# A change to a kernel

A Trainium2 kernel in raw Bass. Each change is traced through the code before it is run; then its result is given, and at the end why.

## The inputs

The reference program's inputs, by name, type and shape:

~~~text
x: float32 [8, 64, 512]
ctx_4096: float32 [8, 1601, 512]
L0_xattn_Wq_d: float32 [512, 64]
L0_xattn_W_qk: float32 [64, 512]
L0_xattn_Wkv_d: float32 [512, 32]
L0_xattn_Wv_u: float32 [32, 512]
L0_attn_freqs_cos: float32 [1, 64]
L0_attn_freqs_sin: float32 [1, 64]
L0_attn_wq: float32 [4096, 512]
L0_attn_wk: float32 [1024, 512]
L0_attn_wv: float32 [1024, 512]
L0_attn_wo: float32 [512, 4096]
L0_attn_k_cache: float32 [128, 32, 8, 128]
L0_attn_v_cache: float32 [128, 32, 8, 128]
L0_attn_block_idx: int32 [16]
L0_ffn_w1: float32 [1792, 512]
L0_ffn_mean_w1: float32 [1792, 512]
L0_ffn_w2: float32 [512, 1792]
L0_ffn_mean_w2: float32 [512, 1792]
L0_ffn_w3: float32 [1792, 512]
L0_ffn_mean_w3: float32 [1792, 512]
~~~

## The kernel

This version passes the check below. Parts that the changes do not touch are left out, as marked.

~~~python
from contextlib import ExitStack
import concourse.bass as bass
from concourse import mybir
F32 = mybir.dt.float32
F32R = mybir.dt.float32r
I32 = mybir.dt.int32
ALU = mybir.AluOpType
ACT = mybir.ActivationFunctionType
AX = mybir.AxisListType
P = 128
BANK = 512
BATCH, SEQ, DIM = 8, 64, 512
TOK = BATCH * SEQ
TT = TOK // P
DC = DIM // P
EPS = 1e-5
XH, LQ, LKV, XHD = 16, 64, 32, 32
NCTX = 1601
FULL = NCTX // P
TAIL = NCTX - FULL * P
KT = FULL + 1
XQ = XH * SEQ
QTILES = XQ // P
GROUPS = P // LKV
PER_GROUP = FULL // GROUPS
MAIN = PER_GROUP * P
SHIFT = 3 * LKV
STACK = SHIFT + 1
UW = 64
OW = XHD + 2
XSCALE = float(LKV) ** -0.5
NH, NKV, HD = 32, 8, 128
REP = NH // NKV
BLOCK, NBLK, TOPK = 32, 128, 16
NSEL = TOPK * BLOCK
ST = NSEL // P
KEYS = NSEL + SEQ
HALF = KEYS // 2
GSCALE = float(HD) ** -0.5
INTER = 1792
CH = INTER // P
SLOTS = 3
PASSES = ((0, 0), (0, 1), (1, 0))
WSIZE = INTER * DIM
PIECE = WSIZE // P // BATCH
def wait(eng, sem, count):
    if isinstance(count, int) and count <= 0:
        return
    eng.wait_ge(sem, count)
def stand_alone(eng, core):
    eng.wait_ge(core.first_stage, 1)
class Core:
    def __init__(self, nc, ctx, arg, out):
        self.nc, self.ctx, self.arg, self.out = nc, ctx, arg, out
        self.psum = ctx.enter_context(nc.psum_tensor("psum", [P, 8, BANK], F32))
        self.x = self.sb("x", [P, TT, DIM])
        self.ident = self.sb("ident", [P, P])
        self.rope = self.sb("rope", [P, P])
        self.turn_square = self.sb("turn_square", [P, 1])
        self.abs_sum = self.sb("abs_sum", [P, BATCH, 3])
        self.cache = self.sb("cache", [P, 2, ST, NKV * HD])
        self.cache_in = self.sem("cache_in")
        self.ctx_in = [self.sem(f"ctx_in{i}") for i in range(2)]
        self.first_stage = self.sem("first_stage_reached")
    def sb(self, name, shape, dt=F32, ctx=None):
        return (ctx or self.ctx).enter_context(self.nc.sbuf_tensor(name, shape, dt))
    def sem(self, name, ctx=None):
        return (ctx or self.ctx).enter_context(self.nc.semaphore(name))
class LayerNorm:
    def __init__(self, core, name, ctx, parts=None, exact=None, exact_tokens=0, first_bank=0):
        self.core, self.parts, self.exact, self.exact_tokens, self.first_bank = core, parts, exact, exact_tokens, first_bank
# ... lines 72 to 85 left out
    def turned(self, j):
        return self.core.psum[:, self.first_bank + j, :].rearrange("p (c t) -> p c t", c=DC)
    def normalise(self, dve):
# ... lines 89 to 98 left out
        for j in range(TT):
            dve.tensor_scalar(self.normed[:, j, :], self.core.x[:, j, :], self.mean_var[:, j, 0:1],
                              self.rstd[:, j:j + 1], ALU.subtract, ALU.mult).then_inc(self.s_norm, 1)
    def root(self, act):
        act.wait_ge(self.s_var, 1)
        act.activation(self.rstd[:, :], self.rstd[:, :], ACT.Sqrt).then_inc(self.s_root, 1)
    def turn(self, pe):
        for j in range(TT):
            pe.wait_ge(self.s_norm, j + 1)
            for c in range(DC):
                mm = pe.transpose(self.core.psum[:, self.first_bank + j, c * P:(c + 1) * P],
                                  self.normed[:, j, c * P:(c + 1) * P], self.core.ident[:, :])
            mm.then_inc(self.s_tr, 1)
    def copy_out(self, act):
        for j in range(TT):
            act.wait_ge(self.s_tr, j + 1)
            n = min(P, self.exact_tokens - j * P)
            if n > 0:
                act.activation(self.exact[:, :, j * P:j * P + n], self.turned(j)[:, :, 0:n],
                               ACT.Copy).then_inc(self.s_exact, 1)
            if self.parts:
                act.activation(self.parts[0][:, :, j * P:(j + 1) * P], self.turned(j), ACT.Copy).then_inc(self.s_high, 1)
    def low_parts(self, dve):
        for j in range(TT):
            dve.wait_ge(self.s_tr, j + 1)
            dve.wait_ge(self.s_high, j + 1)
            cols = slice(j * P, (j + 1) * P)
            dve.tensor_tensor(self.parts[1][:, :, cols], self.turned(j), self.parts[0][:, :, cols],
                              ALU.subtract).then_inc(self.s_low, 1)
def load_and_constants(core, w, xn_t):
    nc, arg = core.nc, core.arg
# ... lines 130 to 145 left out
            def _(sp):
                sp.dma_start(core.x[:, :, :], arg["x"].rearrange("b n e -> (b n) e")
                             .rearrange("(j p) e -> p j e", p=P)).then_inc(s_in, 16)
                sp.dma_start(w["wq_d"][:, :, :], arg["Wq_d"].rearrange("(c p) q -> p c q", p=P)).then_inc(s_w, 16)
                qk = arg["W_qk"].rearrange("q (h l) -> q h l", h=XH)
                for r in range(2):
                    sp.dma_start(w["w_qk"][:, :, r, :], qk).then_inc(s_w, 16)
                sp.dma_start(w["wkv_d"][:, :, :], arg["Wkv_d"].rearrange("(c p) l -> p c l", p=P)).then_inc(s_w, 16)
                for b in range(2):
                    load_context(core, w["ctx_t"], sp, b, b)
            @block.scalar
            def _(act):
                for col, src in ((cos_col, arg["cos"]), (sin_col, arg["sin"])):
                    for odd in range(2):
                        act.dma_start(col[odd:P:2, 0:1], src.rearrange("a i -> i a")).then_inc(s_rot, 16)
                act.wait_ge(s_zero, 2)
                for base in (0, UW):
                    act.dma_start(w["wv_u"][base:base + LKV, :, 0:XHD],
                                  arg["Wv_u"].rearrange("l (h d) -> l h d", h=XH)).then_inc(s_w, 16)
                norm.root(act)
                norm.copy_out(act)
            @block.tensor
            def _(pe):
                pe.wait_ge(s_mask, 5)
                norm.turn(pe)
# ... lines 171 to 217 left out
def load_context(core, ctx_t, sp, b, par):
    ctx = core.arg["ctx"]
    sp.dma_start(ctx_t[par][:, :, :],
                 ctx[bass.ds(b, 1)].rearrange("a p c n -> p (a c) n")).then_inc(core.ctx_in[par], 16)
def gather_cache(core, sp, index):
    keys_by_feature = core.cache[:, 0].rearrange("p t c -> p (t c)")
    width = NKV * BLOCK
    for n in range(TOPK):
        blk = sp.value_load(index[0:1, n:n + 1], min_val=0, max_val=NBLK - 1)
        sp.dma_start(keys_by_feature[:, n * width:(n + 1) * width],
                     core.arg["k_cache"][bass.ds(blk, 1)].rearrange("a d c -> (a d) c")).then_inc(core.cache_in, 16)
        rows = slice((n * BLOCK) % P, (n * BLOCK) % P + BLOCK)
        sp.dma_start(core.cache[rows, 1, n * BLOCK // P, :],
                     core.arg["v_cache"][bass.ds(blk, 1)].rearrange("a k h d -> (a k) (h d)")
                     ).then_inc(core.cache_in, 16)
def load_kv_weights(core, kv, sp, g):
    for k, name in enumerate(("wk", "wv")):
        sp.dma_start(kv["by_feature"][:, g, k, :], core.arg[name][g]).then_inc(kv["in"][g], 16)
def load_query_weight(core, qo, sp, g, i):
    sp.dma_start(qo["wq"][:, i, :], core.arg["wq"][bass.ds(g * REP + i, 1)].rearrange("a p c -> (a p) c")
                 ).then_inc(qo["wq_in"][i], 16)
def load_output_weight(core, qo, sp, g, i):
    sp.dma_start(qo["wo"][:, i, :], core.arg["wo"][bass.ds(g * REP + i, 1)].rearrange("a p c -> (a p) c")
                 ).then_inc(qo["wo_in"][i], 16)
def load_ffn_weights(core, ffn, sp, c, par):
    raw, done = ffn["raw"][par], ffn["in"][par]
    for k, pair in enumerate((("w1", "mean_w1"), ("w3", "mean_w3"), ("w2", "mean_w2"))):
        for i, name in enumerate(pair):
            sp.dma_start(raw[:, k, i, :], core.arg[name][c * P:(c + 1) * P, :]).then_inc(done, 16)
def cross_queries(core, w, xn_t):
    nc = core.nc
    with ExitStack() as own:
# ... lines 250 to 255 left out
        qt = w["q_t"]
        with nc.Block() as block:
            @block.tensor
            def _(pe):
                for c in range(DC):
                    mm = pe.matmul(core.psum[0:LQ, 4, :], w["wq_d"][:, c, :], xn_t[:, c, :],
                                   start=(c == 0), stop=(c == DC - 1))
                mm.then_inc(s_cq, 1)
                pe.wait_ge(s_cq_sb, 1)
                for h in range(XH):
                    wait(pe, s_lo, h - 3)
                    wait(pe, s_hi, h - 3)
                    pe.matmul(core.psum[0:2 * LKV, h % 4, :], w["w_qk"][:, h, :, :], cq_t[:, :],
                              start=True, stop=True).then_inc(s_q, 1)
            @block.scalar
            def _(act):
                act.wait_ge(s_cq, 1)
                act.activation(cq_t[:, :], core.psum[0:LQ, 4, :], ACT.Copy).then_inc(s_cq_sb, 1)
                for h in range(XH):
                    act.wait_ge(s_q, h + 1)
                    act.activation(qt[0:2 * LKV, :, h, :],
                                   core.psum[0:2 * LKV, h % 4, :].rearrange("p (b n) -> p b n", b=BATCH),
                                   ACT.Copy).then_inc(s_hi, 1)
            @block.vector
            def _(dve):
                for h in range(XH):
                    dve.wait_ge(s_hi, h + 1)
                    dve.tensor_tensor(qt[2 * LKV:SHIFT, :, h, :],
                                      core.psum[0:LKV, h % 4, :].rearrange("p (b n) -> p b n", b=BATCH),
                                      qt[0:LKV, :, h, :],
                                      ALU.subtract).then_inc(s_lo, 1)
                dve.wait_ge(s_lo, XH)
PREP = [("compress", 0), ("natural", 0)] + [("stack", k) for k in range(4)]
PREP_SLOT = [0, 2, 8, 9, 10, 11]
PREP_ON_ACT = [kind == "compress" or kind == "stack" and t % 2 == 0 for kind, t in PREP]
PREP_BANK = [(7, 2)[n % 2] for n in range(len(PREP))]
ACT_PREPS = sum(PREP_ON_ACT)
DVE_PREPS = len(PREP) - ACT_PREPS
PIECES = 4
PIECE_KEYS = (402, 400, 400, 400)
PIECE_AT = (0, 402, 802, 1202)
assert sum(PIECE_KEYS) == NCTX + 1
MAXIMA = PIECES * QTILES
MAX_SLOT = [i * (KT - 1) // MAXIMA for i in range(MAXIMA)]
ABS_SLOT = 11
MIX_BANKS = (3, 6)
MAX_BANKS = (0, 1, 3)
def score_bank(b, t):
    return 0 if isinstance(b, int) and b == BATCH - 1 and t % 2 == 1 else 4
def stack_tiles(k):
    return [t for t in range(4 * k, min(4 * k + 4, KT))]
def rows_of(t):
    return P if t < FULL else TAIL
def cross_attention(core, w, own):
    nc, arg, psum = core.nc, core.arg, core.psum
# ... lines 311 to 315 left out
    probs = [core.sb(f"probs{i}", [P, XQ], ctx=own) for i in range(2)]
# ... lines 317 to 350 left out
    def prep_out_wait(eng, b, n):
        wait(eng, s_pact, ACT_PREPS * b + sum(PREP_ON_ACT[:n]))
        wait(eng, s_pdve, DVE_PREPS * b + n - sum(PREP_ON_ACT[:n]))
    steps_static = [(-2, None, None, 0), (-1, None, 0, 1), (0, 0, 1, 2), (1, 1, 2, 3)]
    steps_end = [(6, 6, 7, None), (7, 7, None, None)]
    def run(eng, step):
        for s, back, lead, prep in steps_static:
            step(back, lead, prep, s % 2, s // 2)
        with eng.Fori(1, (BATCH - 2) // 2) as j:
            step(2 * j, 2 * j + 1, 2 * j + 2, 0, j)
            step(2 * j + 1, 2 * j + 2, 2 * j + 3, 1, j)
        for s, back, lead, prep in steps_end:
            step(back, lead, prep, s % 2, s // 2)
    with nc.Block() as block:
        @block.sync
        def _(sp):
            def load_pieces(b):
                wait(sp, s_abs, 3 * b)
                for k, pair in enumerate(wnames):
                    for i, n in enumerate(pair):
                        sp.dma_start(w_raw[:, k, i, :], flat[n][:, bass.ds(b * PIECE, PIECE)]).then_inc(s_raw, 16)
            def load(b, par):
                wait(sp, s_prep, len(PREP) * (b - 2) + 1)
                load_context(core, ctx_t, sp, b, par)
                load_pieces(b)
# ... lines 376 to 385 left out
        def _(pool):
            def place_queries(b, par):
                wait(pool, s_sb, KT * (b - 1))
                pool.tensor_copy(q_now[par][0:SHIFT, :].rearrange("p (h n) -> p h n", h=XH),
                                 q_t[:, bass.ds(b, 1), :, :].rearrange("p a h n -> p (a h) n")
                                 ).then_inc(s_qnow, 1)
            def step(back, lead, prep, par, pair):
                if prep is None:
                    return
# ... lines 395 to 406 left out
                pool.wait_ge(s_part, 3 * prep + 1)
                pool.tensor_tensor(c_stack[:, :, LKV:2 * LKV], c_stage[:, :, :], hi, ALU.subtract).then_inc(s_part, 1)
                pool.tensor_copy(c_stack[:, :, 2 * LKV:SHIFT], hi).then_inc(s_part, 1)
                stand_alone(pool, core)
                pool.wait_ge(s_raw, 96 * (prep + 1))
                for k in range(3):
                    pool.tensor_tensor(w_raw[:, k, 0, :], w_raw[:, k, 0, :], w_raw[:, k, 1, :],
                                       ALU.subtract).then_inc(s_diff, 1)
                if back is not None:
                    stand_alone(pool, core)
# ... lines 417 to 423 left out
        def _(pe):
            def prep_item(b, par, n):
                kind, t = PREP[n]
                bank = PREP_BANK[n]
                prep_out_wait(pe, b, n if n == 0 or kind in ("compress", "natural") else n - 1)
                if kind == "compress":
                    pe.wait_ge(s_ctx[par], 8 * b + (16 if par == 0 else 8))
                    for c in range(DC):
                        for g in range(GROUPS):
# ... lines 433 to 449 left out
            def max_scores(b, par, i):
# ... lines 451 to 459 left out
                pe.matmul(psum[:, MAX_BANKS[i % len(MAX_BANKS)], 0:width], q_now[par][0:SHIFT, qt * P:(qt + 1) * P],
                          c_t[0:SHIFT, par, PIECE_AT[piece]:PIECE_AT[piece] + width],
                          start=True, stop=True).then_inc(s_sa, 1)
            def turn_max(b):
                pe.wait_ge(s_neg, b + 1)
                for qt in range(QTILES):
                    mm = pe.transpose(psum[0:STACK, qt // 4, (qt % 4) * P:(qt % 4 + 1) * P], max_row[:, qt, :],
                                      core.ident[:, :])
                mm.then_inc(s_mt, 1)
            def scores(b, par, t):
                alone = isinstance(b, int) and b == BATCH - 1
                wait(pe, s_exp, KT * b + t - (1 if alone and t else 0))
                bank = score_bank(b, t)
                if t == 0:
                    pe.wait_ge(s_shift, b + 1)
                lhs = c_t[0:STACK, par, t * P:t * P + rows_of(t)]
                for half in range(2):
                    mm = pe.matmul(psum[0:rows_of(t), bank + half, :], lhs,
                                   q_now[par][0:STACK, half * BANK:(half + 1) * BANK], start=True, stop=True)
                mm.then_inc(s_sb, 1)
            def values(b, par, t):
                pe.wait_ge(s_exp, KT * b + t + 1)
                if t == 0:
                    pe.wait_ge(s_cnat, b + 1)
                    wait(pe, s_mix, b)
                for half in range(2):
                    mm = pe.matmul(psum[half * UW:(half + 1) * UW, 6, :], c_nat[0:rows_of(t), par, t, :],
                                   probs[t % 2][0:rows_of(t), half * BANK:(half + 1) * BANK],
                                   start=(t == 0), stop=(t == KT - 1))
                mm.then_inc(s_pv, 1)
            def mix(b, par):
                stand_alone(pe, core)
                pe.wait_ge(s_u, b + 1)
                for h in range(XH):
                    base = UW * (h // 8)
                    cols = slice((h % 8) * SEQ, (h % 8 + 1) * SEQ)
                    mm = pe.matmul(psum[par * SEQ:(par + 1) * SEQ, MIX_BANKS[h // 8], (h % 8) * OW:(h % 8 + 1) * OW],
                                   u_t[base:base + LKV + 1, cols], w["wv_u"][base:base + LKV + 1, h, :],
                                   start=True, stop=True)
                mm.then_inc(s_o, 1)
            def step(back, lead, prep, par, pair):
                for slot in range(KT):
                    if back is not None:
                        scores(back, par, slot)
                    preps = [n for n, at in enumerate(PREP_SLOT) if at == slot and prep is not None]
                    maxima = [i for i, at in enumerate(MAX_SLOT) if at == slot and lead is not None]
                    for k in range(max(len(preps), len(maxima))):
                        if k < len(maxima):
# ... lines 508 to 516 left out
                if back is not None:
                    mix(back, par)
            run(pe, step)
        def prep_out(eng, on_act, b, par, n):
            kind, t = PREP[n]
            bank = PREP_BANK[n]
            done = s_pact if on_act else s_pdve
            def copy(dst, src):
                return eng.activation(dst, src, ACT.Copy) if on_act else eng.tensor_copy(dst, src)
            eng.wait_ge(s_prep, len(PREP) * b + n + 1)
            if kind == "compress":
                copy(c_parts[:, 0:MAIN], psum[:, bank, 0:MAIN])
                copy(c_parts[0:LKV, MAIN:MAIN + TAIL], psum[0:LKV, bank, MAIN:MAIN + TAIL]).then_inc(done, 1)
            elif kind == "natural":
# ... lines 531 to 533 left out
                copy(c_stage[0:TAIL, FULL, :], psum[0:TAIL, bank, MAIN:MAIN + LKV]).then_inc(done, 1)
            else:
                tiles = stack_tiles(t)
                width = sum(rows_of(x) for x in tiles)
# ... lines 538 to 540 left out
        def _(act):
            def step(back, lead, prep, par, pair):
                for slot in range(KT):
                    if back is not None:
                        rows = rows_of(slot)
                        act.wait_ge(s_sb, KT * back + slot + 1)
                        wait(act, s_pv, KT * back + (slot - 1 if slot else 0))
                        act.activation(probs[slot % 2][0:rows, :].rearrange("p (a n) -> p a n", a=2),
                                       psum[0:rows, score_bank(back, slot):score_bank(back, slot) + 2, :],
                                       ACT.Exp, scale=XSCALE).then_inc(s_exp, 1)
                    if prep is not None:
                        for n, at in enumerate(PREP_SLOT):
                            if at == slot and PREP_ON_ACT[n]:
                                prep_out(act, True, prep, par, n)
                if lead is not None:
                    act.wait_ge(s_mt, lead + 1)
                    act.activation(q_now[1 - par][SHIFT:STACK, :].rearrange("p (a n) -> p a n", a=2),
                                   psum[SHIFT:STACK, 0:2, :], ACT.Copy).then_inc(s_shift, 1)
            run(act, step)
        @block.vector
        def _(dve):
            def take_max(b, i):
                qt, piece = divmod(i, PIECES)
                width = PIECE_KEYS[piece] - (piece == PIECES - 1)
                dve.wait_ge(s_sa, MAXIMA * b + i + 1)
                if i == 0:
                    wait(dve, s_neg, b)
                dve.tensor_reduce(max_part[:, qt, piece:piece + 1], psum[:, MAX_BANKS[i % len(MAX_BANKS)], 0:width],
                                  AX.X, ALU.max).then_inc(s_max, 1)
            def abs_sum(b, k):
                dve.wait_ge(s_diff, 3 * b + k + 1)
                dve.tensor_reduce(core.abs_sum[:, bass.ds(b, 1), k], w_raw[:, k, 0, :], AX.X, ALU.add,
                                  apply_absolute_value=True).then_inc(s_abs, 1)
            def step(back, lead, prep, par, pair):
                for slot in range(KT):
                    preps = [n for n, at in enumerate(PREP_SLOT)
                             if at == slot and prep is not None and not PREP_ON_ACT[n]]
                    maxima = [i for i, at in enumerate(MAX_SLOT) if at == slot and lead is not None]
                    for k in range(max(len(preps), len(maxima), 1)):
                        if k < len(maxima):
                            take_max(lead, maxima[k])
                        if k < len(preps):
                            prep_out(dve, False, prep, par, preps[k])
                        if k == 0 and slot == ABS_SLOT and prep is not None:
                            abs_sum(prep, 0)
                            abs_sum(prep, 1)
                if lead is not None:
                    dve.wait_ge(s_max, MAXIMA * (lead + 1))
                    wait(dve, s_mt, lead)
                    dve.tensor_reduce(max_row[:, :, SHIFT], max_part[:, :, :], AX.X, ALU.max,
                                      negate=True).then_inc(s_neg, 1)
                if prep is not None:
                    abs_sum(prep, 2)
                if back is not None:
                    dve.wait_ge(s_pv, KT * (back + 1))
                    wait(dve, s_o, back)
                    dve.tensor_copy(u_t[:, :], psum[:, 6, :]).then_inc(s_u, 1)
                    half_rows = slice(par * SEQ, (par + 1) * SEQ)
                    out = [psum[half_rows, bank, 0:8 * OW].rearrange("p (h w) -> p h w", h=8) for bank in MIX_BANKS]
                    dve.wait_ge(s_o, back + 1)
# ... lines 601 to 605 left out
                    for a in range(2):
                        mm = dve.tensor_tensor(mixed_v[:, 8 * a:8 * a + 8, :], out[a][:, :, 0:XHD],
                                               rden[half_rows, 8 * a:8 * a + 8].unsqueeze(2).to_broadcast(
                                                   [SEQ, 8, XHD]), ALU.mult)
                    mm.then_inc(s_mix, 1)
                    dve.wait_ge(s_mix, back + 1)
                    row = core.x[half_rows, bass.ds(pair, 1), :].rearrange("p a e -> p (a e)")
                    dve.tensor_tensor(row, row, mixed_v.rearrange("p h d -> p (h d)"), ALU.add).then_inc(s_x, 1)
            run(dve, step)
            dve.wait_ge(s_x, BATCH)
def rotated_keys(core, own, norm, kv, qo, xe, k_high, k_low, v_new):
    nc, arg, psum = core.nc, core.arg, core.psum
# ... lines 618 to 627 left out
    def new_key_bank(g):
        return g % 2
    def new_value_bank(g):
        return 3 + g % 2
    def selected_bank(g):
        return (7, 2)[g % 2]
    def selected_keys(g):
        return slice(g * KEYS, g * KEYS + NSEL)
    def new_keys(g):
        return slice(g * KEYS + NSEL, (g + 1) * KEYS)
    with nc.Block() as block:
        @block.sync
        def _(sp):
            for g in range(NKV):
                load_kv_weights(core, kv, sp, g)
            for i in range(REP):
                load_query_weight(core, qo, sp, 0, i)
                load_output_weight(core, qo, sp, 0, i)
        @block.tensor
        def _(pe):
            def rotate_back(g):
                wait(pe, s_lo, g - 1)
                pe.matmul(psum[:, selected_bank(g), :].rearrange("p (n k) -> p n k", n=TOPK), core.rope[:, :],
                          selected[:, :, g, :], start=True, stop=True).then_inc(s_back, 1)
            def new_token(g):
                pe.wait_ge(s_w[g], 32)
                wait(pe, s_nlo, g - 1)
                for c in range(DC):
                    mm = pe.matmul(psum[:, new_key_bank(g), 0:SEQ], kv_t[:, g, 0, c * P:(c + 1) * P], xe[:, c, :],
                                   start=(c == 0), stop=(c == DC - 1))
                mm.then_inc(s_new, 1)
# ... lines 659 to 661 left out
                for c in range(DC):
                    mm = pe.matmul(psum[0:SEQ, new_value_bank(g), 0:P], xe[:, c, :], kv_t[:, g, 1, c * P:(c + 1) * P],
                                   start=(c == 0), stop=(c == DC - 1))
                mm.then_inc(s_vnew, 1)
# ... lines 666 to 671 left out
                new_token(g)
                if g + 2 < NKV:
                    rotate_back(g + 2)
        @block.scalar
        def _(act):
            def high(g):
                act.wait_ge(s_back, g + 1)
                act.activation(k_high[:, selected_keys(g)], psum[:, selected_bank(g), :], ACT.Copy,
                               scale=GSCALE).then_inc(s_hi, 1)
            norm.root(act)
            for g in range(2):
                high(g)
            norm.copy_out(act)
            for g in range(NKV):
                act.wait_ge(s_new, g + 1)
                act.activation(k_high[:, new_keys(g)], psum[:, new_key_bank(g), 0:SEQ], ACT.Copy,
                               scale=core.turn_square[:, 0:1]).then_inc(s_nhi, 1)
                act.wait_ge(s_vnew, g + 1)
                for rows in (slice(0, SEQ), slice(SEQ, 2 * SEQ)):
                    copied = act.activation(v_new[rows, g, :], psum[0:SEQ, new_value_bank(g), 0:P], ACT.Copy)
                copied.then_inc(s_vsb, 1)
                if g + 2 < NKV:
                    high(g + 2)
        @block.vector
        def _(dve):
            def low(g):
                dve.wait_ge(s_hi, g + 1)
                dve.scalar_tensor_tensor(out=k_low[:, selected_keys(g)], in0=psum[:, selected_bank(g), :], scalar=GSCALE,
                                         in1=k_high[:, selected_keys(g)], op0=ALU.mult,
                                         op1=ALU.subtract).then_inc(s_lo, 1)
            norm.normalise(dve)
            for g in range(2):
                low(g)
            norm.low_parts(dve)
            for g in range(NKV):
                dve.wait_ge(s_nhi, g + 1)
                dve.scalar_tensor_tensor(out=k_low[:, new_keys(g)], in0=psum[:, new_key_bank(g), 0:SEQ],
                                         scalar=core.turn_square[:, 0:1], in1=k_high[:, new_keys(g)], op0=ALU.mult,
                                         op1=ALU.subtract).then_inc(s_nlo, 1)
                if g + 2 < NKV:
                    low(g + 2)
            dve.wait_ge(s_lo, NKV)
            dve.wait_ge(s_nlo, NKV)
QUERY_PARTS = ((range(0, 3), range(3, 4), range(4, 5), range(5, 3 * DC)),
               (range(0, 2), range(2, 3), range(3, 4), range(4, 3 * DC)))
def turn_bank(qt):
    return 4 + qt % 2
def grouped_attention(core, own, qo, ffn, xh, xl, k_high, k_low, v_sel, v_new):
    nc, arg, psum = core.nc, core.arg, core.psum
    wq_nat, wo_nat, wq_in, wo_in = qo["wq"], qo["wo"], qo["wq_in"], qo["wo_in"]
    wq_t = [core.sb(f"wq_t_{s}", [P, DC, HD], F32R, ctx=own) for s in ("high", "low")]
    wo_t = [core.sb(f"wo_t_{s}", [P, REP, DIM], F32R, ctx=own) for s in ("high", "low")]
    q_t = [core.sb(f"query_t_{s}", [P, TOK], F32R, ctx=own) for s in ("high", "low")]
    value = [core.sb(f"value_{s}", [P, ST + 1, HD], F32R, ctx=own) for s in ("high", "low")]
    probs = core.sb("head_probs", [P, TT, KEYS], ctx=own)
    probs_t = [core.sb("probs_t_high", [P, ST + 1, TOK], F32R, ctx=own),
               core.sb("probs_t_low", [P, ST, TOK], F32R, ctx=own)]
    mixed_t = [core.sb(f"mixed_t_{s}", [P, REP, TOK], F32R, ctx=own) for s in ("high", "low")]
    neg_max = core.sb("neg_max", [P, TT], ctx=own)
    den = core.sb("den", [P, TT], ctx=own)
    rden = core.sb("inverse_den", [P, TT], ctx=own)
    names = {
        "wqh": "query_weight_high_done", "wql": "query_weight_low_done", "woh": "output_weight_high_done",
        "wol": "output_weight_low_done", "xo": "output_tile_added", "q": "queries_done", "qh": "queries_high_done", "ql": "queries_low_done",
        "s": "head_scores_done", "max": "head_max_done", "exp": "head_probs_done", "rd": "head_den_inverted",
        "norm": "head_probs_scaled", "pt": "head_probs_turned", "th": "turned_high_done", "tl": "turned_low_done",
        "tailh": "tail_high_done", "taill": "tail_low_done", "vh": "value_high_done", "vl": "value_low_done", "pv": "head_mix_done",
        "ah": "mix_high_done", "al": "mix_low_done", "o": "output_tile_done",
    }
    s = {k: core.sem(v, own) for k, v in names.items()}
    def has_weight(g, i):
        return not isinstance(g, int) or REP * g + i < NH - 2
    def run(eng, head):
        for i in range(REP):
            head(0, i, True, i > 0, True)
        with eng.Fori(1, NKV - 1) as g:
            for i in range(REP):
                head(g, i, True, True, True)
        for i in range(REP):
            head(NKV - 1, i, True, True, i < REP - 1)
        head(NKV, 0, False, True, False)
    with nc.Block() as block:
        @block.sync
        def _(sp):
            load_ffn_weights(core, ffn, sp, 0, 0)
            with sp.Fori(1, NKV) as g:
                for i in range(REP):
                    wait(sp, s["wql"], REP * (g - 1) + i + 1)
                    load_query_weight(core, qo, sp, g, i)
                    stand_alone(sp, core)
                    wait(sp, s["wol"], REP * (g - 1) + i + 1)
                    load_output_weight(core, qo, sp, g, i)
        @block.tensor
        def _(pe):
            def queries(products):
                for k in products:
                    (a, b), c = PASSES[k // DC], k % DC
                    mm = pe.matmul(psum[:, 7, :], wq_t[a][:, c, :], (xh, xl)[b][:, c, :],
                                   start=(k == 0), stop=(k == 3 * DC - 1))
                if products[-1] == 3 * DC - 1:
                    mm.then_inc(s["q"], 1)
            def score(g, n, qt):
                wait(pe, s["exp"], TT * n + qt - 1)
                if qt == 0:
                    pe.wait_ge(s["ql"], n + 1)
                for half in range(2):
                    bank = 2 * (qt % 2) + half
                    keys = bass.ds(g * KEYS + half * HALF, HALF)
                    for step, (a, b) in enumerate(PASSES):
                        mm = pe.matmul(psum[:, bank, 0:HALF], q_t[a][:, qt * P:(qt + 1) * P],
                                       (k_high, k_low)[b][:, keys], start=(step == 0), stop=(step == 2))
                mm.then_inc(s["s"], 1)
            def turn_probs(g, i, qt):
                last = REP * g + i - 1
                bank = psum[:, turn_bank(qt), :]
                pe.wait_ge(s["norm"], TT * last + qt + 1)
                wait(pe, s["tl"], TT * last + qt - 1)
                if i == 1 and qt < 2:
                    wait(pe, s["xo"], TT * (g - 1) + qt + 3)
                if qt == 0:
                    wait(pe, s["al"], last)
                for t in range(ST):
                    pe.transpose(bank[:, t * P:(t + 1) * P], probs[:, qt, t * P:(t + 1) * P], core.ident[:, :])
                pe.transpose(psum[0:SEQ, 6, qt * P:(qt + 1) * P], probs[:, qt, NSEL:KEYS],
                             core.ident[:, :]).then_inc(s["pt"], 1)
            def mix(last):
                pe.wait_ge(s["taill"], last + 1)
                pe.wait_ge(s["vl"], 2 * ((last // REP) + 1) if isinstance(last, int) else vl_at[0])
                for step, (a, b) in enumerate(PASSES):
                    for t in range(ST):
                        pe.matmul(psum[:, 6, :], value[a][:, t, :], probs_t[b][:, t, :],
                                  start=(step == 0 and t == 0), stop=False)
                pe.matmul(psum[:, 6, :], value[0][:, ST, :], probs_t[0][:, ST, :], start=False, stop=False)
                pe.matmul(psum[:, 6, :], value[1][0:SEQ, ST, :], probs_t[0][0:SEQ, ST, :],
                          start=False, stop=True).then_inc(s["pv"], 1)
            def output(g, qt):
                bank = psum[:, turn_bank(qt), :]
                if qt == 0:
                    pe.wait_ge(s["wol"], REP * g)
                if qt >= 2:
                    pe.wait_ge(s["xo"], TT * (g - 1) + qt - 1)
                for i in range(REP):
                    if i == REP - 1:
                        wait(pe, s["al"], REP * g)
                    for step, (a, b) in enumerate(PASSES):
                        mm = pe.matmul(bank, mixed_t[a][:, i, qt * P:(qt + 1) * P], wo_t[b][:, i, :],
                                       start=(i == 0 and step == 0), stop=(i == REP - 1 and step == 2))
                mm.then_inc(s["o"], 1)
            vl_at = [None]
            def head(g, i, this, last, nxt):
                n = REP * g + i
                vl_at[0] = 2 * g + (2 if i else 0)
                for qt in range(TT):
                    if this:
                        score(g, n, qt)
                    if nxt and qt < TT - 1:
                        if qt == 0:
                            pe.wait_ge(s["wql"], n + 2)
                        queries(QUERY_PARTS[i == 0][qt])
                    if last:
                        turn_probs(g, i, qt)
                if nxt:
                    queries(QUERY_PARTS[i == 0][TT - 1])
                if last:
                    mix(n - 1)
                if i == 0 and last:
                    for qt in range(TT):
                        output(g, qt)
            pe.wait_ge(s["wql"], 1)
            queries(range(3 * DC))
            run(pe, head)
        @block.scalar
        def _(act):
            flat_high = wq_t[0][:, :, :].rearrange("p c d -> p (c d)")
            def query_weight_high(g, i):
                act.wait_ge(wq_in[i], 16 * (g + 1))
                act.activation(flat_high, wq_nat[:, i, :], ACT.Copy).then_inc(s["wqh"], 1)
            def queries_high(n):
                act.wait_ge(s["q"], n + 1)
                act.activation(q_t[0][:, :], psum[:, 7, :], ACT.Copy).then_inc(s["qh"], 1)
            def head(g, i, this, last, nxt):
                n = REP * g + i
                for qt in range(TT - 1):
                    if this:
                        exponential(n, qt)
                    if last:
                        turned_high(g, i, qt)
                if last:
                    turned_high(g, i, TT - 1)
                    act.activation(probs_t[0][0:SEQ, ST, :], psum[0:SEQ, 6, :], ACT.Copy).then_inc(s["tailh"], 1)
                if this:
                    exponential(n, TT - 1)
                if nxt:
                    queries_high(n + 1)
                if nxt and has_weight(g, i):
                    query_weight_high(g + (i + 2) // REP, (i + 2) % REP)
                if this and i > 0:
                    output_weight_high(g, i)
                if last:
                    act.wait_ge(s["pv"], n)
                    act.activation(mixed_t[0][:, (i - 1) % REP, :], psum[:, 6, :], ACT.Copy).then_inc(s["ah"], 1)
                if this and i == 0:
                    output_weight_high(g, i)
            def exponential(n, qt):
                act.wait_ge(s["max"], TT * n + qt + 1)
                wait(act, s["pt"], TT * (n - 1) + qt + 1)
                act.activation(probs[:, qt, :].rearrange("p (a k) -> p a k", a=2),
                               psum[:, 2 * (qt % 2):2 * (qt % 2) + 2, 0:HALF],
                               ACT.Exp, bias=neg_max[:, qt:qt + 1], accum_out=den[:, qt:qt + 1]).then_inc(s["exp"], 1)
            def turned_high(g, i, qt):
                act.wait_ge(s["pt"], TT * (REP * g + i - 1) + qt + 1)
                act.activation(probs_t[0][:, 0:ST, qt * P:(qt + 1) * P],
                               psum[:, turn_bank(qt), :].rearrange("p (t q) -> p t q", t=ST),
                               ACT.Copy).then_inc(s["th"], 1)
            def output_weight_high(g, i):
                act.wait_ge(wo_in[i], 16 * (g + 1))
                if i == 0:
                    wait(act, s["o"], TT * g)
                act.activation(wo_t[0][:, i, :], wo_nat[:, i, :], ACT.Copy).then_inc(s["woh"], 1)
            query_weight_high(0, 0)
            queries_high(0)
            query_weight_high(0, 1)
            run(act, head)
        @block.vector
        def _(dve):
            def query_weight_low(g, i):
                dve.wait_ge(s["wqh"], REP * g + i + 1)
                dve.tensor_tensor(flat_wq(1), wq_nat[:, i, :], flat_wq(0), ALU.subtract).then_inc(s["wql"], 1)
            def queries_low(n):
                dve.wait_ge(s["qh"], n + 1)
                dve.tensor_tensor(q_t[1][:, :], psum[:, 7, :], q_t[0][:, :], ALU.subtract).then_inc(s["ql"], 1)
            def values_low(g):
                dve.wait_ge(s["vh"], 2 * g + 2)
                dve.tensor_tensor(value[1][:, 0:ST, :], v_sel[:, :, bass.ds(g * HD, HD)], value[0][:, 0:ST, :],
                                  ALU.subtract).then_inc(s["vl"], 1)
                dve.tensor_tensor(value[1][0:SEQ, ST, :], v_new[0:SEQ, bass.ds(g, 1), :].rearrange("p a d -> p (a d)"),
                                  value[0][0:SEQ, ST, :], ALU.subtract).then_inc(s["vl"], 1)
            def flat_wq(a):
                return wq_t[a][:, :, :].rearrange("p c d -> p (c d)")
            def turned_low(g, i, qt):
                dve.wait_ge(s["th"], TT * (REP * g + i - 1) + qt + 1)
                dve.tensor_tensor(probs_t[1][:, 0:ST, qt * P:(qt + 1) * P],
                                  psum[:, turn_bank(qt), :].rearrange("p (t q) -> p t q", t=ST),
                                  probs_t[0][:, 0:ST, qt * P:(qt + 1) * P], ALU.subtract).then_inc(s["tl"], 1)
            def invert(n, qt):
                dve.wait_ge(s["exp"], TT * n + qt + 1)
                wait(dve, s["norm"], TT * (n - 1) + qt + 1)
                dve.reciprocal(rden[:, qt:qt + 1], den[:, qt:qt + 1]).then_inc(s["rd"], 1)
            def output_weight_low(g, i):
                dve.wait_ge(s["woh"], REP * g + i + 1)
                dve.tensor_tensor(wo_t[1][:, i, :], wo_nat[:, i, :], wo_t[0][:, i, :],
                                  ALU.subtract).then_inc(s["wol"], 1)
            def head(g, i, this, last, nxt):
                n = REP * g + i
                for qt in range(TT):
                    if this:
                        dve.wait_ge(s["s"], TT * n + qt + 1)
                        wait(dve, s["exp"], TT * (n - 1) + qt + 1)
                        dve.tensor_reduce(neg_max[:, qt:qt + 1],
                                          psum[:, 2 * (qt % 2):2 * (qt % 2) + 2, 0:HALF],
                                          AX.XY, ALU.max, negate=True).then_inc(s["max"], 1)
                    if qt > 0 and last:
                        turned_low(g, i, qt - 1)
                    if qt > 0 and this:
                        invert(n, qt - 1)
                if last:
                    turned_low(g, i, TT - 1)
                    dve.wait_ge(s["tailh"], n)
                    dve.tensor_tensor(probs_t[0][SEQ:P, ST, :], psum[0:SEQ, 6, :], probs_t[0][0:SEQ, ST, :],
                                      ALU.subtract).then_inc(s["taill"], 1)
                if this:
                    invert(n, TT - 1)
                if nxt:
                    queries_low(n + 1)
                if nxt and has_weight(g, i):
                    query_weight_low(g + (i + 2) // REP, (i + 2) % REP)
                if this and i > 0:
                    output_weight_low(g, i)
                if last:
                    dve.wait_ge(s["ah"], n)
                    j = (i - 1) % REP
                    dve.tensor_tensor(mixed_t[1][:, j, :], psum[:, 6, :], mixed_t[0][:, j, :],
                                      ALU.subtract).then_inc(s["al"], 1)
                if i == 0 and last:
                    for qt in range(TT):
                        dve.wait_ge(s["o"], TT * (g - 1) + qt + 1)
                        dve.tensor_tensor(core.x[:, qt, :], psum[:, turn_bank(qt), :],
                                          core.x[:, qt, :], ALU.add).then_inc(s["xo"], 1)
                if this and i == 0:
                    output_weight_low(g, i)
                    values_low(g)
            query_weight_low(0, 0)
            queries_low(0)
            query_weight_low(0, 1)
            run(dve, head)
            dve.wait_ge(s["xo"], TT * NKV)
        @block.gpsimd
        def _(pool):
            def values(g):
                pool.tensor_copy(value[0][:, 0:ST, :], v_sel[:, :, bass.ds(g * HD, HD)]).then_inc(s["vh"], 1)
                pool.tensor_copy(value[0][:, ST, :],
                                 v_new[:, bass.ds(g, 1), :].rearrange("p a d -> p (a d)")).then_inc(s["vh"], 1)
            def head(g, i, this, last, nxt):
                n = REP * g + i
                if not this:
                    return
                for qt in range(TT):
                    pool.wait_ge(s["rd"], TT * n + qt + 1)
                    pool.tensor_tensor(probs[:, qt, :], probs[:, qt, :], rden[:, qt:qt + 1].to_broadcast([P, KEYS]),
                                       ALU.mult).then_inc(s["norm"], 1)
                if i == 0:
                    wait(pool, s["pv"], n)
                    values(g)
            pool.wait_ge(core.cache_in, 2 * TOPK * 16)
            run(pool, head)
def feed_forward(core, own, norm, ffn, xh, xl):
    nc, arg, psum = core.nc, core.arg, core.psum
# ... lines 989 to 1014 left out
    def gate_bank(c, k):
        return 4 + 2 * (c % 2) + k
    with nc.Block() as block:
        @block.sync
        def _(sp):
            for c in range(1, CH):
                wait(sp, s_quant, 3 * (c - SLOTS + 1))
                load_ffn_weights(core, ffn, sp, c, c % SLOTS)
            out = core.out.rearrange("b n e -> (b n) e").rearrange("(j p) e -> p j e", p=P)
            for j in range(TT):
                sp.wait_ge(s_x, j + 1)
                sp.dma_start(out[:, j, :], core.x[:, j, :]).then_inc(s_out, 16)
            sp.wait_ge(s_out, 16 * TT)
        @block.gpsimd
        def _(pool):
            pool.memset(ones[:, :], 1.0).then_inc(s_ones, 1)
            for c in range(CH):
                pool.wait_ge(s_raw[c % SLOTS], 96 * (c // SLOTS + 1))
                wait(pool, s_wl, 3 * (c - 1))
                pool.tensor_tensor(quant[c % 2][:, :, :], raw[c % SLOTS][:, :, 0, :], raw[c % SLOTS][:, :, 1, :],
                                   ALU.subtract).then_inc(s_diff, 1)
        @block.tensor
        def _(pe):
            def gates(c, k):
                wait(pe, s_silu if k == 0 else s_h, c - 1)
                pe.wait_ge(s_wl, 3 * c + k + 1)
                for step, (a, b) in enumerate(PASSES):
                    for i in range(DC):
                        mm = pe.matmul(psum[:, gate_bank(c, k), :], w_t[c % SLOTS][a][:, k, i * P:(i + 1) * P],
                                       (xh, xl)[b][:, i, :], start=(step == 0 and i == 0),
                                       stop=(step == 2 and i == DC - 1))
                mm.then_inc(s_gu[k], 1)
            def down(c):
                pe.wait_ge(s_hl, c + 1)
                pe.wait_ge(s_wl, 3 * c + 3)
                for qt in range(TT):
                    for step, (a, b) in enumerate(PASSES):
                        mm = pe.matmul(psum[:, qt, :], hid[c % 2][a][:, qt * P:(qt + 1) * P],
                                       w_t[c % SLOTS][b][:, 2, :], start=(c == 0 and step == 0),
                                       stop=(c == CH - 1 and step == 2), skip_group_check=True)
                mm.then_inc(s_d, 1)
            pe.wait_ge(s_ones, 1)
            pe.wait_ge(s_tot, 1)
            pe.matmul(psum[:, 6, 0:3], ones[:, :], total[:, :], start=True, stop=True).then_inc(s_all, 1)
            norm.turn(pe)
            pe.wait_ge(s_co, 1)
# ... lines 1061 to 1068 left out
        def _(act):
            def signs(c):
                act.wait_ge(s_diff, c + 1)
                act.activation(quant[c % 2][:, :, :], quant[c % 2][:, :, :], ACT.Sign).then_inc(s_sign, 1)
            def high(c):
                wait(act, s_d, c - SLOTS + 1)
                for k in range(3):
                    act.wait_ge(s_quant, 3 * c + k + 1)
                    act.activation(w_t[c % SLOTS][0][:, k, :], quant[c % 2][:, k, :], ACT.Copy).then_inc(s_wh, 1)
            norm.root(act)
            signs(0)
# ... lines 1080 to 1082 left out
            for c in range(CH):
# ... lines 1084 to 1090 left out
                wait(act, s_d, c - 1)
                act.activation(hid[c % 2][0][:, :], hidden[:, :], ACT.Copy).then_inc(s_hh, 1)
                if c + 2 < CH:
                    high(c + 2)
# ... lines 1095 to 1097 left out
        def _(dve):
            def prepare(c):
                par = c % SLOTS
                dve.wait_ge(s_sign, c + 1)
                for k in range(3):
                    dve.scalar_tensor_tensor(out=quant[c % 2][:, k, :], in0=quant[c % 2][:, k, :],
                                             scalar=coeff[:, k:k + 1], in1=raw[par][:, k, 1, :], op0=ALU.mult,
                                             op1=ALU.add).then_inc(s_quant, 1)
                for k in range(3):
                    dve.wait_ge(s_wh, 3 * c + k + 1)
                    dve.tensor_tensor(w_t[par][1][:, k, :], quant[c % 2][:, k, :], w_t[par][0][:, k, :],
                                      ALU.subtract).then_inc(s_wl, 1)
            dve.tensor_reduce(total[:, :], core.abs_sum[:, :, :].rearrange("p b k -> p k b"), AX.X,
                              ALU.add).then_inc(s_tot, 1)
# ... lines 1112 to 1118 left out
            for c in range(CH):
# ... lines 1120 to 1124 left out
                dve.tensor_tensor(hid[c % 2][1][:, :], hidden[:, :], hid[c % 2][0][:, :],
                                  ALU.subtract).then_inc(s_hl, 1)
                if c + 2 < CH:
                    prepare(c + 2)
# ... lines 1129 to 1131 left out
def layer(nc, out, **arg):
    with ExitStack() as ctx:
        core = Core(nc, ctx, arg, out)
        with ExitStack() as own:
            even_ctx = core.cache.rearrange("p a t c -> p (a t c)")[:, 0:DC * NCTX].rearrange("p (c n) -> p c n", c=DC)
            w = {
# ... lines 1138 to 1144 left out
                "max_row": core.sb("max_row", [P, QTILES, STACK], ctx=own),
                "q_t": core.sb("q_t", [SHIFT, BATCH, XH, SEQ], F32R, ctx=own),
            }
            with ExitStack() as first:
# ... lines 1149 to 1159 left out
        with ExitStack() as own:
            k_high = core.sb("k_high", [P, NKV * KEYS], F32R, ctx=own)
            k_low = core.sb("k_low", [P, NKV * KEYS], F32R, ctx=own)
            v_new = core.sb("v_new", [P, NKV, HD], ctx=own)
            xh = core.sb("attn_x_high", [P, DC, TOK], F32R, ctx=own)
# ... lines 1165 to 1171 left out
            with ExitStack() as first:
# ... lines 1173 to 1175 left out
                }
                xe = core.sb("new_tokens", [P, DC, SEQ], ctx=first)
                norm = LayerNorm(core, "norm2", first, parts=(xh, xl), exact=xe, exact_tokens=SEQ, first_bank=3)
                rotated_keys(core, first, norm, kv, qo, xe, k_high, k_low, v_new)
            grouped_attention(core, own, qo, ffn, xh, xl, k_high, k_low, v_sel, v_new)
# ... lines 1181 to 1186 left out
INPUTS = {
# ... lines 1188 to 1194 left out
def context_by_feature(a):
    return a.reshape(BATCH, NCTX, DC, P).transpose(0, 3, 2, 1)
def heads_by_feature(a):
    return a.reshape(-1, HD, DC, P).transpose(0, 3, 2, 1).reshape(-1, P, DIM)
def output_by_head(a):
    return a.T.reshape(NH, HD, DIM)
def keys_by_feature(a):
    return a.transpose(0, 3, 2, 1).reshape(NBLK, HD, NKV * BLOCK)
def gates_by_feature(a):
    return a.reshape(CH, P, DC, P).transpose(0, 3, 2, 1).reshape(INTER, DIM)
def down_by_hidden(a):
    return a.T
LAYOUTS = {"ctx": context_by_feature,
# ... lines 1208 to 1211 left out
def kernel(**inputs):
# ... lines 1213 to 1218 left out
    for short, name in INPUTS.items():
# ... lines 1220 to 1224 left out
        args[short] = nc.dram_tensor(f"in_{name}_dram", a.shape, _mybir.dt.from_np(a.dtype),
                                     kind="ExternalInput").ap()
    out = nc.dram_tensor("out_0_dram", (BATCH, SEQ, DIM), F32, kind="ExternalOutput").ap()
# ... lines 1228 to 1231 left out
~~~

## The check

Each version is built for the chip and then run in the instruction-level simulator with its race detector on. The run must end, and the outputs must be finite and agree with the reference within bounds. A version can fail by a data race, a semaphore race, a deadlock, NaN or inf, wrong values, a read of memory that it has not written, or a refusal by the build. The simulator fills memory that was never written with NaN and refuses most reads of bytes that still belong to an earlier tile. The race detector takes semaphore waits and drains, with what follows from them, as order. Queue order serves between TensorE's matmuls and transposes, except in the row-tile case below; on another engine it does not order a compute instruction's write after an earlier compute instruction's read, whatever the distance. It also counts as data races, when nothing orders them, two engines on one PSUM bank and 32-partition quadrant, reads included; two matmuls from different row tiles of one tiling mode into one bank and quadrant; and two Pool instructions in which different Q7 cores both read or both write the same 16 partitions, the cores being counted from each operand's start partition. A wait on an engine's compute instruction covers its earlier compute instructions. Most reads of SBUF or PSUM bytes last written under another tensor's name are refused, padding included.

## Change 1, to the kernel above

~~~diff
--- before.py
+++ after.py
@@ -714,6 +714,9 @@
             dve.wait_ge(s_nlo, NKV)
 QUERY_PARTS = ((range(0, 3), range(3, 4), range(4, 5), range(5, 3 * DC)),
                (range(0, 2), range(2, 3), range(3, 4), range(4, 3 * DC)))
+TAIL_COLS = slice(HALF, HALF + P)
+def tail_bank(qt):
+    return 2 * (qt % 2) + qt // 2
 def turn_bank(qt):
     return 4 + qt % 2
 def grouped_attention(core, own, qo, ffn, xh, xl, k_high, k_low, v_sel, v_new):
@@ -739,6 +742,9 @@
         "ah": "mix_high_done", "al": "mix_low_done", "o": "output_tile_done",
     }
     s = {k: core.sem(v, own) for k, v in names.items()}
+    tails = psum[0:SEQ, 0:TT, TAIL_COLS].rearrange("p (u v) q -> p u v q", u=2)
+    def by_tail_bank(rows):
+        return rows.rearrange("p (v u q) -> p u v q", v=2, u=2)
     def has_weight(g, i):
         return not isinstance(g, int) or REP * g + i < NH - 2
     def run(eng, head):
@@ -789,18 +795,23 @@
                 if i == 1 and qt < 2:
                     wait(pe, s["xo"], TT * (g - 1) + qt + 3)
                 if qt == 0:
-                    wait(pe, s["al"], last)
+                    wait(pe, s["taill"], last)
                 for t in range(ST):
                     pe.transpose(bank[:, t * P:(t + 1) * P], probs[:, qt, t * P:(t + 1) * P], core.ident[:, :])
-                pe.transpose(psum[0:SEQ, 6, qt * P:(qt + 1) * P], probs[:, qt, NSEL:KEYS],
+                pe.transpose(psum[0:SEQ, tail_bank(qt), TAIL_COLS], probs[:, qt, NSEL:KEYS],
                              core.ident[:, :]).then_inc(s["pt"], 1)
             def mix(last):
+                wait(pe, s["al"], last)
+                pe.wait_ge(s["th"], TT * (last + 1))
+                for t in range(ST):
+                    pe.matmul(psum[:, 6, :], value[0][:, t, :], probs_t[0][:, t, :], start=(t == 0), stop=False)
+                pe.wait_ge(s["vl"], 2 * ((last // REP) + 1) if isinstance(last, int) else vl_at[0])
+                for t in range(ST):
+                    pe.matmul(psum[:, 6, :], value[1][:, t, :], probs_t[0][:, t, :], start=False, stop=False)
+                pe.wait_ge(s["tl"], TT * (last + 1))
+                for t in range(ST):
+                    pe.matmul(psum[:, 6, :], value[0][:, t, :], probs_t[1][:, t, :], start=False, stop=False)
                 pe.wait_ge(s["taill"], last + 1)
-                pe.wait_ge(s["vl"], 2 * ((last // REP) + 1) if isinstance(last, int) else vl_at[0])
-                for step, (a, b) in enumerate(PASSES):
-                    for t in range(ST):
-                        pe.matmul(psum[:, 6, :], value[a][:, t, :], probs_t[b][:, t, :],
-                                  start=(step == 0 and t == 0), stop=False)
                 pe.matmul(psum[:, 6, :], value[0][:, ST, :], probs_t[0][:, ST, :], start=False, stop=False)
                 pe.matmul(psum[:, 6, :], value[1][0:SEQ, ST, :], probs_t[0][0:SEQ, ST, :],
                           start=False, stop=True).then_inc(s["pv"], 1)
@@ -858,7 +869,7 @@
                         turned_high(g, i, qt)
                 if last:
                     turned_high(g, i, TT - 1)
-                    act.activation(probs_t[0][0:SEQ, ST, :], psum[0:SEQ, 6, :], ACT.Copy).then_inc(s["tailh"], 1)
+                    act.activation(by_tail_bank(probs_t[0][0:SEQ, ST, :]), tails, ACT.Copy).then_inc(s["tailh"], 1)
                 if this:
                     exponential(n, TT - 1)
                 if nxt:
@@ -937,8 +948,8 @@
                 if last:
                     turned_low(g, i, TT - 1)
                     dve.wait_ge(s["tailh"], n)
-                    dve.tensor_tensor(probs_t[0][SEQ:P, ST, :], psum[0:SEQ, 6, :], probs_t[0][0:SEQ, ST, :],
-                                      ALU.subtract).then_inc(s["taill"], 1)
+                    dve.tensor_tensor(by_tail_bank(probs_t[0][SEQ:P, ST, :]), tails,
+                                      by_tail_bank(probs_t[0][0:SEQ, ST, :]), ALU.subtract).then_inc(s["taill"], 1)
                 if this:
                     invert(n, TT - 1)
                 if nxt:
~~~

### Trace

1. Hunks in diff order.
- Hunk 1: adds `TAIL_COLS` = columns 288:416 (KEYS 576, HALF 288) and `tail_bank`: qt 0, 1, 2, 3 → banks 0, 2, 1, 3.
- Hunk 2: adds `tails`, a view of `psum[0:64, 0:4, 288:416]`, and `by_tail_bank`, a view of a 512-column row.
- Hunk 3, `turn_probs`: at qt 0 the wait on `al` becomes one on `taill`. The tail transpose moves from bank 6 to `tail_bank(qt)`.
- Hunk 3, `mix`: waits on `al`, `th`, `vl`, `tl`, `taill` are placed between passes into bank 6.
- Hunk 4: ACT's tail copy reads `tails` (banks 0 to 3) and raises `tailh`.
- Hunk 5: DVE's tail subtraction reads `tails` and raises `taill`.

2. Shapes and indexing. `tails` index (u, v) is bank 2u+v. `tail_bank(qt)` has u = qt%2 and v = qt//2, so that bank holds qt = 2v+u. `by_tail_bank` splits columns as (v u q), putting block 2v+u at (u, v). For bank 1: u=0, v=1, block 2, and `tail_bank(2)` is 1. The orders agree. Columns 288:416 end inside a 512-column bank. Both operands have a partition dim plus three. DVE has one PSUM input and one SBUF input, both starting at partition 0, and the output starts at 64, as before.

3. Does a score matmul with `start=True` harm a tail in its bank? Scores write columns 0:288. The Trainium skill's PSUM page says that `first_mm` clears bits over the bank but leaves unwritten data alone. Each score half runs its three passes consecutively on PE, so no transpose interrupts a group. A tail is complete after one transpose. Closed for values.

4. `mix` now starts with `value[0]` before the `vl` wait. Is `value[0]` written by then? For mix(0), `th >= 4` implies `pt` and thus `norm >= 4`, but Pool issues `values(0)` after those norms, so `th` alone does not cover it. Another chain does: DVE runs `values_low(0)` with `dve.wait_ge(s["vh"], 2)` at the end of head 0, before max(1,0). exp(1,0) waits `max >= 5`. PE's score(1,2) waits `exp >= 4+2-1 = 5`. Hence vh=2 precedes mix(0). The same chain serves each middle group; at head (g,0), mix(4g-1) uses the older group's values, and Pool waits `pv >= 4g` before replacing them.

5. Bank 6 and the moved waits. mix(last) waits `al >= last`, so DVE's preceding bank 6 read is finished; DVE itself waited on `ah`, covering ACT's read. `probs_t[1]` is covered by `tl >= 4(last+1)`, the tail rows by `taill >= last+1`, and `value[1]` by `vl`. At last=0 the `al` wait is skipped, and no earlier mix has used the bank. These places hold.

6. PE's new tail write against `exponential`. PE at head n runs score(qt), query matmuls, then turn_probs(qt). exp(n,0) reads banks 0 and 1, and waits `pt >= 4(n-1)+1`, so tail(0) comes first. tail(2) writes bank 1 after score(2), which waited `exp >= 4n+1`. tail(1) into bank 2 is covered by exp(n,1)'s pt wait, and tail(3) into bank 3 follows score(3)'s `exp >= 4n+2`. exp(n,2) and exp(n,3) wait for pt of qt 2 and 3. ACT's exponentials are ordered against the tail writes.

7. PE's new tail write against DVE's max. Take head (0,1), n=1, qt=0. PE issues score into banks 0 and 1, with `mm.then_inc(s["s"], 1)` taking s to 5. Then it waits `wql >= 3`, runs two query matmuls, and enters `turn_probs` with last=0: `norm >= 1`; `tl` wait count -1, skipped; `xo` count -1, skipped; `taill` count 0, skipped. The tail transpose writes bank 0, partitions 0:64. DVE's max(1,0) waits `s >= 5` and `exp >= 1`, then reads `psum[:, 0:2, 0:288]`.
Does anything put one before the other? The s increment sits on a score matmul preceding the transpose, so the max does not follow the transpose. exp(0,0) does not depend on the transpose of head 0. In the other direction, `norm >= 1` follows invert(0,0), and `wql >= 3` follows `query_weight_low(0,2)`; both precede max(1,0) in DVE's program. Neither direction is ordered. Disjoint columns do not help: the bank and quadrants 0 and 1 are shared.

8. Middle trip, n=5 (g=1, i=1), qt=2. score(2) waits `exp >= 21`; max(5,2) reads banks 0 and 1 once `s >= 23`. tail(2) writes bank 1 after `norm >= 19` and `tl >= 17`. The tl increment 17 is turned_low(0), which DVE issues after max(5,1) but before max(5,2). So max(5,2) and tail(2) are again unordered. On the final head (8,0), `this` is false and there is no max.

9. ACT and DVE reads of `tails`. In head 1, ACT's tail copy reads all four banks after `pt >= 4`, with no wait for max(1,3), which reads banks 2 and 3. Then ACT goes straight to exp(1,3), reading banks 2 and 3, once `max >= 8`. DVE's tail subtraction waits only `tailh >= 1` and reads banks 0 to 3, after max(1,3) in its own program. Nothing orders exp(1,3) against that subtraction. The PSUM page warns that reads colliding with reads on one bank and quadrant count too.

10. Could the waits circle? exp(1,0) needs pt 5-4=1, which needs `norm >= 1`, `wql >= 3` and score(1,0), all from head 0 work. `tailh` needs pt 4; pt 4 needs score(1,3), which needs exp(1,1), which needs pt 2. ACT issues exp(1,3) after the tail copy, and PE does not need it for pt 4. mix(0) waits `taill >= 1`, which needs tailh and turned_low(3) only. No cycle appears.

11. Weighing. The indexing, values and mix waits hold. The fault met first is in head (0,1): DVE's max of scores in banks 0 and 1 and PE's tail transpose into bank 0 share a bank and quadrants with no order between them. The later ACT/DVE read pairs on banks 2 and 3 are further conflicts of the same kind. The lack of order is in the program on every schedule, so the forecast is a PSUM bank race.

Verdict before the run: it fails with a data race (chance of passing: 4 in 100).

### Result

The version failed with a data race.

~~~text
PsumBankConflict: PSUM bank conflict (core 0): DVE READ(psum) and the earlier PE WRITE(psum) both use PSUM bank 0, partitions 0-31, and nothing orders them: the earlier instruction is PE instruction #1346 and engine DVE is only synchronized with PE instructions through #1338.
Prior Instruction I-4048 :  PE Matmult out=[dt.float32@psum_set+288:[[4096, 64], [1, 128]]] in=[dt.float32@ident_set:[[128, 128], [1, 128]], dt.float32@head_probs_set+512:[[2304, 128], [1, 64]]] start_tensor_calc=True stop_tensor_calc=True is_transpose=True tile_size=(128, 64) tile_position=(0, 0)  update:S[head_probs_turned]++1
Current Instruction I-5792 : DVE TensorReduce wait:S[head_probs_done]>=1 out=[dt.float32@neg_max_set:[[4, 128], [1, 1]]] in=[dt.float32@psum_set:[[4096, 128], [512, 2], [1, 288]]] op=AluOpType.max axis=AxisListType.XY negate=True  update:S[head_max_done]++1
~~~

## Trying a fix

Step 7 found it: PE #1346 is head 0's first tail transpose into bank 0, and DVE's head_probs_done>=1 marks max(1,0), synchronized only through #1338. The repair issues each tail before its bank's scores; for step 9's pairs, ACT copies tails after exp(n,3).

~~~diff
--- before.py
+++ after.py
@@ -788,4 +788,13 @@
                                        (k_high, k_low)[b][:, keys], start=(step == 0), stop=(step == 2))
                 mm.then_inc(s["s"], 1)
+            def turn_tail(n, qt, this):
+                if this:
+                    wait(pe, s["exp"], TT * n + qt - 1)
+                elif qt == 0:
+                    wait(pe, s["exp"], TT * n)
+                if qt == 0:
+                    wait(pe, s["taill"], n - 1)
+                pe.wait_ge(s["norm"], TT * (n - 1) + qt + 1)
+                pe.transpose(psum[0:SEQ, tail_bank(qt), TAIL_COLS], probs[:, qt, NSEL:KEYS], core.ident[:, :])
             def turn_probs(g, i, qt):
                 last = REP * g + i - 1
@@ -795,10 +804,7 @@
                 if i == 1 and qt < 2:
                     wait(pe, s["xo"], TT * (g - 1) + qt + 3)
-                if qt == 0:
-                    wait(pe, s["taill"], last)
                 for t in range(ST):
-                    pe.transpose(bank[:, t * P:(t + 1) * P], probs[:, qt, t * P:(t + 1) * P], core.ident[:, :])
-                pe.transpose(psum[0:SEQ, tail_bank(qt), TAIL_COLS], probs[:, qt, NSEL:KEYS],
-                             core.ident[:, :]).then_inc(s["pt"], 1)
+                    mm = pe.transpose(bank[:, t * P:(t + 1) * P], probs[:, qt, t * P:(t + 1) * P], core.ident[:, :])
+                mm.then_inc(s["pt"], 1)
             def mix(last):
                 wait(pe, s["al"], last)
@@ -834,4 +840,6 @@
                 vl_at[0] = 2 * g + (2 if i else 0)
                 for qt in range(TT):
+                    if last:
+                        turn_tail(n, qt, this)
                     if this:
                         score(g, n, qt)
@@ -870,7 +878,8 @@
                 if last:
                     turned_high(g, i, TT - 1)
-                    act.activation(by_tail_bank(probs_t[0][0:SEQ, ST, :]), tails, ACT.Copy).then_inc(s["tailh"], 1)
                 if this:
                     exponential(n, TT - 1)
+                if last:
+                    act.activation(by_tail_bank(probs_t[0][0:SEQ, ST, :]), tails, ACT.Copy).then_inc(s["tailh"], 1)
                 if nxt:
                     queries_high(n + 1)
~~~

Each tail now waits for the bank's last exponential, and the score count that max awaits comes later on PE. ACT's tail copy follows exp(n,3), hence max(n,3); `tailh` then orders DVE's subtraction, and mix's `taill` wait holds back the next scores. The new risk is a cycle: scores now wait for the previous head's norm, which needs nothing later. The last head waits for exp 128 only. A hidden fault elsewhere remains possible. Chance of passing: 88 in 100.

The patched version passed the check.

The run confirms the two moves together; neither was tested alone, and the patched version was not run on a chip. The patch cures the fault. It gives up overlap: scores of query tile qt now wait for the previous head's `norm` of that tile, and the end of `mix` waits for exp(n,3). The moved `taill` wait adds no order, since `mix` already has it. In the last head the tails wait for `norm` >= 125 to 128 and `taill` >= 31 besides `exp` >= 128.

## Why change 1 failed

The rule, in the check and the Trainium skill's PSUM page, is bank and 32-partition quadrant, not address. Before the change, tails lay in bank 6, behind `wait(pe, s["al"], last)`, and banks 0 to 3 held only scores. That page measures an error and wrong reads even at disjoint columns, so a chip would be harmed if the two accesses overlap.

The trace in hindsight. Step 7 decided it, and the message names exactly its pair. Step 7 is false in "runs two query matmuls": with i=1, `QUERY_PARTS[i == 0][qt]` is `range(0, 3)`, three, which with four transposes and the tail makes the eight instructions after #1338, up to and including #1346.

Step 10 is false in "needs tailh and turned_low(3) only": DVE must first pass max(1,3), waiting `s` >= 8, and invert(1,2), waiting `exp` >= 7. No cycle follows, since ACT issues exp(1,2) before its tail copy.

Step 6 is false in its close, "ACT's exponentials are ordered against the tail writes": head (8,0) issues no score, so nothing orders exp(31,3), which reads banks 2 and 3 and comes after ACT's tail copy, against tail(1) into bank 2, which waits only `norm` >= 126 and `tl` >= 124. The patched version closes this with its wait for `exp` >= 128 at qt 0.

Step 9's ACT/DVE read pairs on banks 2 and 3 were not shown by the failing run: the checker stopped earlier. The patched version orders them by placing the tail copy after exp(n,3), which itself waits for max(n,3). No step rested on left-out lines.

To carry over. When a PSUM result moves into unused columns of a bank that another engine still reads or writes, check that every access by another engine to that bank and quadrant is ordered against the new one, by a wait or by what follows from other waits; disjoint columns do not help.
